# A change to a kernel

A Trainium2 kernel in raw Bass. Each change is traced through the code before it is run; then its result is given, and at the end why.

## The inputs

From the reference program:

~~~python
kernel_name = 'mk_prb_d1_jaxref_r8_a0e742'
~~~

The reference program's inputs, by name, type and shape:

~~~text
L0_attn_X: float32 [8, 256, 128]
L0_attn_W_q: float32 [128, 128]
L0_attn_W_k: float32 [128, 128]
L0_attn_W_v: float32 [128, 128]
L0_attn_b_q: float32 [128]
L0_attn_b_k: float32 [128]
L0_attn_b_v: float32 [128]
L0_ffn_Wqkv: float32 [6, 128, 3072]
L0_ffn_q_scale: float32 [6, 64]
L0_ffn_k_scale: float32 [6, 64]
L0_ffn_Wo: float32 [6, 1024, 128]
L0_ffn_ln_g: float32 [6, 128]
L0_ffn_ln_b: float32 [6, 128]
L0_ffn_W1: float32 [6, 128, 682]
L0_ffn_b1: float32 [6, 682]
L0_ffn_W2: float32 [6, 341, 128]
L0_ffn_b2: float32 [6, 128]
~~~

## The kernel

This version passes the check below. Parts that the changes do not touch are left out, as marked.

~~~python
from contextlib import ExitStack
import concourse.bass as bass
import numpy as np
from concourse import mybir
F32 = mybir.dt.float32
F32R = mybir.dt.float32r
BF16 = mybir.dt.bfloat16
ALU = mybir.AluOpType
ACT = mybir.ActivationFunctionType
AX = mybir.AxisListType
P = 128
SEQS, LEN = 8, 256
TILES = LEN // P
DEPTH, HEADS, DH, WIN = 6, 16, 64, 32
INNER = HEADS * DH
HD = DH // 2
PAIRS = HEADS // 2
HID = int(P * 4 * 2 / 3)
HCH = 3
HLAST = HID - 2 * P
STEPS = DEPTH * SEQS
CH = 512
CHH = CH // DH
QKV = 3 * INNER
WLOADS = 6
WCH = QKV // CH
MASKED = -1.0e30
DEEP = 4
QK_BANK, V_BANK = (2, 0, 1, 2, 0, 2, 0, 2), (1, 0, 1, 1)
EPS = 1e-5
def nth(per, n, e):
    return max(0, n * per + e)
def live(n):
    return 0 <= n < STEPS
def program(nc, X, Wq, Wk, Wv, bq, bk, bv, Wqkv, q_scale, k_scale, Wo, ln_g, ln_b, W1, b1, W2, b2,
            rot_base, masks, ident_f, out):
    ctx = ExitStack()
    with ctx:
        def sb(name, cols, dt=F32):
            return ctx.enter_context(nc.sbuf_tensor(name, [P, cols], dt))
        def sem(name):
            return ctx.enter_context(nc.semaphore(name))
        def sems(name, k):
            return [sem(f"{name}{i}") for i in range(k)]
        ident = sb("ident", P)
        identh = sb("identh", P, BF16)
        mask = sb("mask", 4 * 64, BF16)
        maskf = sb("maskf", 4 * 64)
        x_tok = sb("x_tok", SEQS * TILES * P)
        acc = sb("acc", SEQS * TILES * P)
        w_new = sb("w_new", QKV)
        w_hi = sb("w_hi", QKV, F32R)
        w_lo = sb("w_lo", QKV, F32R)
        w_o = sb("w_o", 2 * PAIRS * P)
        w_1 = sb("w_1", 2 * 2 * HID)
        w_2 = sb("w_2", 2 * HCH * P)
        b_1 = sb("b_1", 2 * HCH * DEPTH)
        gain = sb("gain", DEPTH)
        shift = sb("shift", DEPTH)
        rbase = sb("rbase", 4 * TILES * DH)
        scales = sb("scales", 2 * DEPTH * DH)
        rtab = sb("rtab", DEPTH * 4 * TILES * DH)
        xin = sb("xin", 2 * TILES * P)
        xs = sb("xs", 2 * TILES * P)
        x_hi = sb("x_hi", 2 * LEN, F32R)
        x_lo = sb("x_lo", 2 * LEN, F32R)
        sq = sb("sq", 2 * CH)
        t1 = sb("t1", 2 * CH)
        t2 = sb("t2", 2 * CH)
        rot = sb("rot", TILES * 4 * CH)
        n2 = sb("n2", TILES * 2 * HEADS)
        n2c = sb("n2c", TILES * 2 * HEADS)
# ... lines 73 to 79 left out
        eps = sb("eps", TILES)
        qt = sb("qt", PAIRS * LEN)
        kt = sb("kt", PAIRS * (WIN + LEN))
        v = sb("v", TILES * INNER)
        vb = sb("vb", TILES * INNER)
        es = sb("es", 2 * CH)
        m8 = sb("m8", 2 * PAIRS)
        s8 = sb("s8", 2 * PAIRS)
        r8 = sb("r8", 2 * PAIRS)
        pz = sb("pz", 2 * PAIRS * P)
        ot = sb("ot", PAIRS * LEN)
        stat = sb("stat", TILES * 6)
        mv = sb("mv", TILES * 2)
# ... lines 93 to 95 left out
        xg = sb("xg", LEN)
        gt = sb("gt", HCH * LEN)
        ht = sb("ht", HCH * LEN)
        place = 0
        def early(cols):
            nonlocal place
            place += cols
            return rot[:, place - cols:place]
        aw = early(3 * P)
        abv = early(P)
        axin = early(LEN)
        ax = early(LEN)
        aq = early(LEN)
        ak = early(LEN)
        av = early(2 * LEN)
        aprob = early(TILES * LEN)
        apt = early(TILES * LEN)
        abq = sb("abq", 2)
        st0 = sb("st0", SEQS * TILES * 6)
        mv0 = sb("mv0", SEQS * TILES * 2)
        ve0 = sb("ve0", SEQS * TILES)
        rs0 = sb("rs0", SEQS * TILES)
        am2 = sb("am2", TILES)
        as2 = sb("as2", TILES)
        ar2 = sb("ar2", TILES)
        bank = [ctx.enter_context(nc.psum_tensor(f"bank{i}", [P, CH], F32)) for i in range(8)]
        pQ = bank[0:3]
        pT, pS, pP, pO, pF = bank[3:8]
        s_const = sem("s_const")
        s_x = sem("s_x")
        s_wq = sem("s_wq")
        s_wh = sems("s_wh", WCH)
        s_wl = sems("s_wl", WCH)
        s_w = sem("s_w")
        s_zero = sem("s_zero")
        s_rbase = sem("s_rbase")
        s_x0 = sem("s_x0")
        s_xready = sem("s_xready")
        s_xin = sems("s_xin", 2)
        s_xt = sem("s_xt")
        s_xh = sem("s_xh")
        s_xl = sem("s_xl")
        s_qk = sem("s_qk")
        s_vp = sems("s_vp", 4)
        s_sq = sem("s_sq")
        s_rot = sem("s_rot")
# ... lines 142 to 148 left out
        s_rn = sem("s_rn")
        s_sc = sems("s_sc", 8)
        s_qt = sems("s_qt", 8)
        s_qte = sems("s_qte", 8)
        s_v = sems("s_v", 4)
        s_vb = sems("s_vb", TILES)
        s_s = sem("s_s")
        s_max = sem("s_max")
# ... lines 157 to 184 left out
        s_out = sem("s_out")
        def layer(n):
            return n // SEQS
        def par(n):
            return (n // SEQS) % 2
        def tokens(t, n, T, k=1):
            o = (n % SEQS) * (TILES * P) + T * P
            return t[:, o:o + k * P]
        def buffer(t, n, w):
            return t[:, (n % 2) * w:(n % 2 + 1) * w]
        def width(j):
            return P if j < HCH - 1 else HLAST
        def heads(a):
            return a.rearrange("p (h c) -> p h c", c=DH)
        def table(n, kind, T):
            off = layer(n) * (4 * TILES * DH) + (kind * TILES + T) * DH
            return rtab[:, off:off + DH]
        def over(a, k, w):
            return a.unsqueeze(2).to_broadcast([P, k, w])
        qt3 = qt[:, :].rearrange("p (a t) -> p a t", a=PAIRS)
        kt3 = kt[:, :].rearrange("p (a t) -> p a t", a=PAIRS)
        pz4 = pz[:, :].rearrange("p (b s c) -> p b s c", b=2, s=2)
        pz5 = pz[:, :].rearrange("p (b s h q) -> p b s h q", b=2, s=2, h=HEADS)
        ot6 = ot[:, :].rearrange("p (a t s l q) -> p a t s l q", a=PAIRS, t=TILES, s=2, l=2)
        def some(s):
            return 0 <= s < SEQS
        block = ctx.enter_context(nc.Block())
        @block.sync
        def _(sp):
            sp.dma_start(acc[:, :].rearrange("p (s t c) -> p s t c", s=SEQS, t=TILES),
                         X.rearrange("s (t p) c -> p s t c", p=P)).then_inc(s_x, 16)
            for dst, src in ((ident[:, :], ident_f), (maskf[:, :], masks),
                             (rbase[:, :], rot_base),
                             (aw[:, 0:P], Wq), (aw[:, P:2 * P], Wk), (aw[:, 2 * P:3 * P], Wv),
                             (abq[:, 0:1], bq.rearrange("(p a) -> p a", a=1)),
                             (abq[:, 1:2], bk.rearrange("(p a) -> p a", a=1)),
                             (abv[:, :], bv.partition_broadcast(P)),
                             (scales[:, 0:DEPTH * DH], q_scale.rearrange("l c -> (l c)").partition_broadcast(P)),
                             (scales[:, DEPTH * DH:], k_scale.rearrange("l c -> (l c)").partition_broadcast(P)),
                             ):
                sp.dma_start(dst, src).then_inc(s_const, 16)
            for dst, src in ((gain, ln_g), (shift, ln_b)):
                sp.dma_start(dst[:, :], src.rearrange("l c -> c l"), allow_slow_non_contiguous=True)\
                  .then_inc(s_const, 16)
            def weights(l):
                p = l % 2
                sp.wait_ge(s_w, max(0, l - 1) * 16 * WLOADS)
                sp.dma_start(w_o[:, p * PAIRS * P:(p + 1) * PAIRS * P].rearrange("p (a c) -> p a c", a=PAIRS),
                             Wo[l * INNER:(l + 1) * INNER, :].rearrange("(a p) c -> p a c", p=P)).then_inc(s_w, 16)
                sp.dma_start(w_1[:, p * 2 * HID:(p + 1) * 2 * HID], W1[l * P:(l + 1) * P, :]).then_inc(s_w, 16)
                for j in range(HCH):
                    rows = width(j)
                    o = (p * HCH + j) * P
                    sp.dma_start(w_2[0:rows, o:o + P], W2[l * HID + j * P:l * HID + j * P + rows, :])\
                      .then_inc(s_w, 16)
                o = (p * HCH + HCH - 1) * P
                sp.dma_start(w_2[HLAST:HLAST + 1, o:o + P], b2[l:l + 1, :]).then_inc(s_w, 16)
            def qkv_weights(l):
                for c in range(WCH):
                    sp.wait_ge(s_wl[c], l)
                sp.dma_start(w_new[:, :], Wqkv[l * P:(l + 1) * P, :]).then_inc(s_wq, 16)
            qkv_weights(0)
            for half in range(2):
                for j in range(HCH):
                    o, c = (half * HCH + j) * DEPTH, half * HID + j * P
                    sp.dma_start(b_1[0:width(j), o:o + DEPTH], b1[:, c:c + width(j)].rearrange("l c -> c l"),
                                 allow_slow_non_contiguous=True).then_inc(s_const, 16)
            weights(0)
            weights(1)
            qkv_weights(1)
            def shifted(n, dst, signal):
                src = tokens(x_tok, n, 0, TILES).rearrange("p (t c) -> p t c", t=TILES)
                dst = buffer(dst, n, LEN).rearrange("p (t c) -> p t c", t=TILES)
                h = P // 2
                sp.dma_start(dst[16:P, :, h:], src[15:P - 1, :, h:]).then_inc(signal, 16)
                sp.dma_start(dst[1:16, :, h:], src[0:15, :, h:]).then_inc(signal, 16)
                sp.dma_start(dst[0:1, 1, h:], src[P - 1:P, 0, h:]).then_inc(signal, 16)
                sp.dma_start(dst[:, :, 0:h], src[:, :, 0:h]).then_inc(signal, 16)
            def load_x(n):
                if n < SEQS:
                    sp.wait_ge(s_x0, n + 1)
                else:
                    sp.wait_ge(s_xready, n - SEQS + 1)
                sp.wait_ge(s_xt, nth(1, n, -1))
                shifted(n, xin, s_xin[n % 2])
            def load_xs(n):
                sp.wait_ge(s_mid, nth(TILES, n, TILES))
                sp.wait_ge(s_xn, nth(1, n, -1))
                shifted(n, xs, s_xs[n % 2])
            def copy_v0(n):
                for c in range(2):
                    sp.wait_ge(s_v[c], n + 1)
                sp.wait_ge(s_av, nth(4, n - 1, 2))
                sp.dma_start(vb[WIN:P, 0:INNER], v[0:P - WIN, 0:INNER]).then_inc(s_vb[0], 16)
            def copy_v1(n):
                for c in range(4):
                    sp.wait_ge(s_v[c], n + 1)
                sp.wait_ge(s_av, nth(4, n - 1, 4))
                sp.dma_start(vb[0:WIN, INNER:], v[P - WIN:P, 0:INNER]).then_inc(s_vb[1], 16)
                sp.dma_start(vb[WIN:P, INNER:], v[0:P - WIN, INNER:]).then_inc(s_vb[1], 16)
            def later_weights(n):
                if n % SEQS == 0 and 0 < n // SEQS < DEPTH - 1:
                    l = n // SEQS + 1
                    sp.wait_ge(s_xready, n)
                    weights(l)
                    qkv_weights(l)
            sp.wait_ge(s_zero, 2)
            def iteration(n):
                if live(n - 5):
                    later_weights(n - 5)
                if live(n - 3):
                    copy_v1(n - 3)
                if live(n - 1):
                    load_x(n - 1)
                if live(n - 3):
                    copy_v0(n - 3)
                if live(n - 4):
                    load_xs(n - 4)
            for n in range(STEPS + DEEP):
                iteration(n)
            sp.wait_ge(s_fin, 1)
            sp.dma_start(out.rearrange("s (t p) c -> p s t c", p=P),
                         acc[:, :].rearrange("p (s t c) -> p s t c", s=SEQS, t=TILES)).then_inc(s_out, 16)
            sp.wait_ge(s_out, 16)
        NCONST = 19
        @block.gpsimd
        def _(pool):
            g = nc.gpsimd
# ... lines 313 to 318 left out
            g.memset(kt[:, :], 0.0).then_inc(s_zero, 1)
            pool.wait_ge(s_l0, 2 * SEQS * TILES)
            g.tensor_scalar(ve0[:, :].unsqueeze(2), mv0[:, :].rearrange("p (k a) -> p k a", a=2)[:, :, 1:2],
                            EPS, 1.0, ALU.add, ALU.mult).then_inc(s_l0p, 1)
            pool.wait_ge(s_l0p, 1)
            g.tensor_tensor(rs0[:, :], ve0[:, :], minus_half[:, 0:SEQS * TILES], ALU.pow).then_inc(s_l0p, 1)
            pool.wait_ge(s_const, 16 * NCONST)
            rt = rtab[:, :].rearrange("p (l k t c) -> p l k t c", l=DEPTH, k=4, t=TILES)
            rb = rbase[:, :].rearrange("p (k t c) -> p k t c", k=4, t=TILES)
            sc = scales[:, :].rearrange("p (z l c) -> p z l c", z=2, l=DEPTH)
            for z in range(2):
                for T in range(TILES):
                    g.tensor_tensor(rt[:, :, 2 * z, T, :], sc[:, z],
                                    rb[:, 2 * z, T, :].unsqueeze(1).to_broadcast([P, DEPTH, DH]), ALU.mult)
                    for h in range(2):
                        last = g.tensor_tensor(
                            rt[:, :, 2 * z + 1, T, h * HD:(h + 1) * HD], sc[:, z, :, (1 - h) * HD:(2 - h) * HD],
                            rb[:, 2 * z + 1, T, h * HD:(h + 1) * HD].unsqueeze(1).to_broadcast([P, DEPTH, HD]),
                            ALU.mult)
            last.then_inc(s_rbase, 1)
            def split_lo(l, c):
                pool.wait_ge(s_wh[c], l + 1)
                w = slice(c * CH, (c + 1) * CH)
                g.tensor_tensor(w_lo[:, w], w_new[:, w], w_hi[:, w].bitcast(F32), ALU.subtract).then_inc(s_wl[c], 1)
            def next_lo(n, c):
                if n % SEQS == SEQS - 1 and n < STEPS - 1:
                    split_lo(layer(n) + 1, c)
            def add(n, i):
                pool.wait_ge(s_rot, nth(8, n, i + 1))
                pool.wait_ge(s_qt[i], n)
                b = (i % 2) * CH
                g.tensor_tensor(rot[:, i * CH:(i + 1) * CH], t1[:, b:b + CH], t2[:, b:b + CH], ALU.add)\
                 .then_inc(s_add, 1)
            def scale(n, i):
                T, m = i // 4, i % 4
                pool.wait_ge(s_add, nth(8, n, i + 1))
                pool.wait_ge(s_rn, nth(TILES, n, T + 1))
                c = heads(rot[:, i * CH:(i + 1) * CH])
                r = rnorm[:, T * 2 * HEADS + m * CHH:T * 2 * HEADS + (m + 1) * CHH]
                g.tensor_tensor(c, c, over(r, CHH, DH), ALU.mult).then_inc(s_sc[i], 1)
            def divide(n, u):
                pool.wait_ge(s_rec, nth(4, n, u + 1))
                e = heads(es[:, (u % 2) * CH:(u % 2 + 1) * CH])
                g.tensor_tensor(e, e, over(r8[:, (u % 2) * PAIRS:(u % 2 + 1) * PAIRS], PAIRS, DH), ALU.mult)\
                 .then_inc(s_p, 1)
            def deviation(n):
                pool.wait_ge(s_mv, 2 * n + 2)
                g.tensor_tensor(ve[:, :].unsqueeze(2), mv[:, :].rearrange("p (k a) -> p k a", a=2)[:, :, 1:2],
                                eps[:, :].unsqueeze(2), ALU.add).then_inc(s_ve, 1)
                pool.wait_ge(s_ve, n + 1)
                g.tensor_tensor(rstd[:, :], ve[:, :], minus_half[:, 0:TILES], ALU.pow).then_inc(s_rstd, 1)
            def normalise(n):
                pool.wait_ge(s_rstd, n + 1)
                pool.wait_ge(s_xnt, n)
                x = buffer(xs, n, LEN)
                for T in range(TILES):
                    last = g.tensor_scalar(xn[:, T * P:(T + 1) * P], x[:, T * P:(T + 1) * P], mv[:, 2 * T:2 * T + 1],
                                           rstd[:, T:T + 1], ALU.subtract, ALU.mult)
                last.then_inc(s_xn, 1)
            for c in range(WCH):
                split_lo(0, c)
            def iteration(n):
                if live(n - 4):
                    deviation(n - 4)
                if live(n - 1):
                    add(n - 1, 3)
                if live(n - 2):
                    divide(n - 2, 0)
                if live(n - 4):
                    normalise(n - 4)
                if live(n - 1):
                    next_lo(n - 1, 0)
                    add(n - 1, 4)
                if live(n - 2):
                    next_lo(n - 2, 5)
                if live(n - 1):
                    scale(n - 1, 1)
                    next_lo(n - 1, 1)
                    scale(n - 1, 3)
                    scale(n - 1, 0)
                if live(n - 2):
                    divide(n - 2, 1)
                    next_lo(n - 2, 4)
                if live(n - 1):
                    scale(n - 1, 2)
                    next_lo(n - 1, 2)
                    add(n - 1, 5)
                    next_lo(n - 1, 3)
                    scale(n - 1, 4)
                    add(n - 1, 6)
                if live(n - 2):
                    divide(n - 2, 2)
                if live(n - 1):
                    scale(n - 1, 6)
                    scale(n - 1, 5)
                    add(n - 1, 7)
                if live(n - 2):
                    divide(n - 2, 3)
                if live(n - 1):
                    scale(n - 1, 7)
                if live(n):
                    add(n, 0)
                    add(n, 1)
                    add(n, 2)
            for n in range(STEPS + DEEP):
                iteration(n)
        @block.scalar
        def _(act):
# ... lines 427 to 429 left out
            def first_copy_p(s):
                act.wait_ge(s_a["pt"], nth(1, s, 1))
                act.wait_ge(s_a["o"], nth(1, s - 1, 1))
                a.activation(apt[:, :], pP[:, :], ACT.Copy).then_inc(s_a["pte"], 1)
            def first_copy_x(s):
                act.wait_ge(s_a["t"], nth(1, s, 1))
                act.wait_ge(s_a["qkv"], nth(3, s - 1, 3))
                a.activation(ax[:, :], pT[:, 0:LEN], ACT.Copy).then_inc(s_a["x"], 1)
            def first_bias(s):
                act.wait_ge(s_a["qkv"], nth(3, s, 1))
                act.wait_ge(s_a["s"], nth(1, s - 1, 1))
                a.activation(aq[:, :], pQ[0][:, 0:LEN], ACT.Identity, bias=abq[:, 0:1]).then_inc(s_a["q"], 1)
                act.wait_ge(s_a["qkv"], nth(3, s, 2))
                a.activation(ak[:, :], pQ[1][:, 0:LEN], ACT.Identity, bias=abq[:, 1:2]).then_inc(s_a["k"], 1)
            def first_exps(s):
                act.wait_ge(s_a["neg"], nth(1, s, 1))
                act.wait_ge(s_a["pt"], nth(1, s - 1, 1))
                act.wait_ge(s_a["rec"], nth(1, s - 1, 1))
                for T in range(TILES):
                    a.activation(aprob[:, T * LEN:(T + 1) * LEN], pS[:, T * LEN:(T + 1) * LEN], ACT.Exp,
                                 scale=float(P) ** -0.5, bias=am2[:, T:T + 1],
                                 accum_out=as2[:, T:T + 1]).then_inc(s_a["exp"], 1)
            def first_attention(s):
                if some(s - 1):
                    first_copy_p(s - 1)
                if some(s + 1):
                    first_copy_x(s + 1)
                if some(s):
                    first_exps(s)
                if some(s + 1):
                    first_bias(s + 1)
            def split_hi(l, c):
                act.wait_ge(s_wq, 16 * (l + 1))
                if l:
                    if c < 4:
                        act.wait_ge(s_qk, nth(8, l * SEQS - 1, 4 + c + 1))
                    else:
                        act.wait_ge(s_vp[c - 2], l * SEQS)
                a.activation(w_hi[:, c * CH:(c + 1) * CH], w_new[:, c * CH:(c + 1) * CH], ACT.Copy).then_inc(s_wh[c], 1)
            def next_hi(n, c):
                if n % SEQS == SEQS - 1 and n < STEPS - 1:
                    split_hi(layer(n) + 1, c)
            for s in range(-1, SEQS + 1):
                first_attention(s)
                if 0 <= s < WCH:
                    split_hi(0, s)
            def exp_and_log():
                a.add_instruction(mybir.InstLoadActFuncSet(name=nc.get_next_instruction_name(),
                                                           engine=mybir.EngineType.Activation, act_func_set_id=6))
            def take_x(n):
                act.wait_ge(s_xt, n + 1)
                act.wait_ge(s_qk, nth(8, n - 1, 0))
                act.wait_ge(s_vp[3], nth(1, n, -1))
                a.activation(buffer(x_hi, n, LEN), pT[:, 0:LEN], ACT.Copy).then_inc(s_xh, 1)
            def square(n, i):
                act.wait_ge(s_qk, nth(8, n, i + 1))
                act.wait_ge(s_n2, nth(8, n, i - 1))
                a.activation(sq[:, (i % 2) * CH:(i % 2 + 1) * CH], pQ[QK_BANK[i]][:, :], ACT.Square)\
                 .then_inc(s_sq, 1)
            def copy_v(n, k):
                T = k // 2
                act.wait_ge(s_vp[k], n + 1)
                act.wait_ge(s_av, nth(4, n - 1, 2 * T + 1))
                act.wait_ge(s_vb[1], 32 * n)
                if T == 0:
                    act.wait_ge(s_vb[0], 16 * n)
                a.activation(v[:, k * CH:(k + 1) * CH], pQ[V_BANK[k]][:, :], ACT.Copy).then_inc(s_v[k], 1)
            def take_qk(n, i):
                T, m = i // 4, i % 4
                act.wait_ge(s_qt[i], n + 1)
                act.wait_ge(s_s, nth(4, n - 1, (1 if T == 0 and m < 2 else 3) + 1))
                pr = slice(4 * (m % 2), 4 * (m % 2) + 4)
                if m < 2:
                    dst = qt3[:, pr, T * P:(T + 1) * P]
                else:
                    dst = kt3[:, pr, WIN + T * P:WIN + (T + 1) * P]
                a.activation(dst, pT[:, :].rearrange("p (a t) -> p a t", a=4), ACT.Copy).then_inc(s_qte[i], 1)
            def norms(T):
                return slice(T * 2 * HEADS, (T + 1) * 2 * HEADS)
            def guard(n, T):
                act.wait_ge(s_n2, nth(8, n, 4 * T + 4))
                act.wait_ge(s_newton, nth(TILES, n - 1, T + 1))
                a.activation(n2c[:, norms(T)], n2[:, norms(T)], ACT.Relu, bias=tiny[:, 0:1]).then_inc(s_n2c, 1)
            def logarithm(n, T):
                act.wait_ge(s_n2c, nth(TILES, n, T + 1))
                a.activation(logs[:, norms(T)], n2c[:, norms(T)], ACT.Ln, bias=tiny[:, 1:2]).then_inc(s_log, 1)
            def first_root(n, T):
                act.wait_ge(s_log, nth(TILES, n, T + 1))
                act.wait_ge(s_rn, nth(TILES, n - 1, T + 1))
                a.activation(root[:, norms(T)], logs[:, norms(T)], ACT.Exp, scale=-0.5).then_inc(s_root, 1)
            def half_square(n, T):
                act.wait_ge(s_root, nth(TILES, n, T + 1))
                act.wait_ge(s_newton, nth(TILES, n - 1, T + 1))
                a.activation(half_sq[:, norms(T)], root[:, norms(T)], ACT.Square, scale=0.5 ** 0.5)\
                 .then_inc(s_half, 1)
            def exps(n, u):
                act.wait_ge(s_sub, nth(4, n, u + 1))
                e = es[:, (u % 2) * CH:(u % 2 + 1) * CH]
                a.activation(e, e, ACT.Exp, scale=8.0).then_inc(s_exp, 1)
            def take_p(n, u):
                act.wait_ge(s_pt, nth(4, n, u + 1))
                act.wait_ge(s_av, nth(4, n, u - 1))
                for s in range(2):
                    r = slice(64 * s, 64 * s + 64)
                    a.activation(pz4[r, u % 2, s, :], pP[r, :], ACT.Copy).then_inc(s_pte, 1)
            def take_o(n, u):
                T, al = u // 2, 1 - u % 2
                act.wait_ge(s_av, nth(4, n, u + 1))
                act.wait_ge(s_wo, nth(TILES, n - 1, T + 1))
                a.activation(ot6[:, :, T, :, al, :], pO[:, :].rearrange("p (a s q) -> p a s q", a=PAIRS, s=2),
                             ACT.Copy).then_inc(s_ot, 1)
            def affine(n):
                act.wait_ge(s_xnt, n + 1)
                act.wait_ge(s_hid, nth(HCH, n - 1, HCH))
                l = layer(n)
                a.activation(xg[:, :], pF[:, 0:LEN], ACT.Identity, bias=shift[:, l:l + 1], scale=gain[:, l:l + 1])\
                 .then_inc(s_xg, 1)
            def gelu(n, j):
                act.wait_ge(s_hid, nth(HCH, n, j + 1))
                act.wait_ge(s_hm, nth(HCH, n - 1, j + 1))
                w, o = width(j), (HCH + j) * DEPTH + layer(n)
                a.activation(gt[0:w, j * LEN:(j + 1) * LEN], pF[0:w, LEN:2 * LEN], ACT.Gelu, bias=b_1[0:w, o:o + 1])\
                 .then_inc(s_gg, 1)
                if j == HCH - 1:
                    exp_and_log()
            exp_and_log()
            def iteration(n):
                if live(n - 2):
                    exps(n - 2, 3)
                if live(n - 1):
                    copy_v(n - 1, 0)
                if live(n):
                    take_x(n)
                if live(n - 2):
                    take_o(n - 2, 0)
                if live(n - 1):
                    copy_v(n - 1, 1)
                if live(n - 4):
                    gelu(n - 4, 0)
                if live(n):
                    square(n, 0)
# ... lines 571 to 585 left out
                    square(n, 3)
                if live(n - 2):
                    take_o(n - 2, 2)
                if live(n - 4):
                    gelu(n - 4, 2)
                if live(n - 1):
                    exps(n - 1, 0)
                if live(n):
                    square(n, 4)
                    next_hi(n, 0)
                    guard(n, 0)
                    logarithm(n, 0)
                if live(n - 1):
                    take_qk(n - 1, 7)
                if live(n - 2):
                    take_p(n - 2, 3)
                if live(n - 1):
                    exps(n - 1, 1)
                if live(n):
                    first_root(n, 0)
                if live(n - 1):
                    copy_v(n - 1, 3)
                    next_hi(n - 1, 5)
                if live(n):
                    half_square(n, 0)
                    square(n, 5)
                    next_hi(n, 1)
                if live(n - 1):
                    take_p(n - 1, 0)
                if live(n - 2):
                    take_o(n - 2, 3)
                if live(n - 1):
                    copy_v(n - 1, 2)
                    next_hi(n - 1, 4)
                if live(n):
                    square(n, 6)
                    next_hi(n, 2)
                    take_qk(n, 1)
                if live(n - 1):
                    exps(n - 1, 2)
                if live(n):
                    square(n, 7)
                    next_hi(n, 3)
                if live(n - 3):
                    affine(n - 3)
                if live(n):
                    take_qk(n, 3)
                    guard(n, 1)
                    logarithm(n, 1)
                    first_root(n, 1)
                    half_square(n, 1)
                    take_qk(n, 0)
# ... lines 638 to 640 left out
                if live(n):
                    take_qk(n, 4)
            for n in range(STEPS + DEEP):
                iteration(n)
        @block.vector
        def _(dve):
# ... lines 647 to 659 left out
            def first_normalise(s):
                for k in range(TILES * s, TILES * (s + 1)):
                    last = d.tensor_scalar(x_tok[:, k * P:(k + 1) * P], acc[:, k * P:(k + 1) * P],
                                           mv0[:, 2 * k:2 * k + 1], rs0[:, k:k + 1], ALU.subtract, ALU.mult)
                last.then_inc(s_x0, 1)
            def first_take_in(s):
                dve.wait_ge(s_x0, nth(1, s, 1))
                dve.wait_ge(s_a["t"], nth(1, s - 1, 1))
                d.tensor_copy(axin[:, :], x_tok[:, bass.ds(s * LEN, LEN)]).then_inc(s_a["xin"], 1)
            def first_maxima(s):
                dve.wait_ge(s_a["s"], nth(1, s, 1))
                dve.wait_ge(s_a["exp"], nth(2, s - 1, 2))
                d.tensor_reduce(am2[:, :], pS[:, :].rearrange("p (t k) -> p t k", t=TILES), op=ALU.max, axis=AX.X)\
                 .then_inc(s_a["max"], 1)
                dve.wait_ge(s_a["max"], nth(1, s, 1))
                d.tensor_scalar(am2[:, :], am2[:, :], -float(P) ** -0.5, None, ALU.mult).then_inc(s_a["neg"], 1)
            def first_bias(s):
                dve.wait_ge(s_a["qkv"], nth(3, s, 3))
                dve.wait_ge(s_a["o"], nth(1, s - 2, 1))
                d.tensor_tensor(av[:, bass.ds((s % 2) * LEN, LEN)].rearrange("p (t c) -> p t c", t=TILES),
                                pF[:, 0:LEN].rearrange("p (t c) -> p t c", t=TILES),
                                abv[:, :].unsqueeze(1).to_broadcast([P, TILES, P]), ALU.add).then_inc(s_a["v"], 1)
            def first_add(s):
                dve.wait_ge(s_a["rec"], nth(1, s, 1))
                dve.wait_ge(s_a["o"], nth(1, s, 1))
                for T in range(TILES):
                    o = acc[:, bass.ds(s * LEN + T * P, P)]
                    last = d.scalar_tensor_tensor(out=o, in0=pO[:, T * P:(T + 1) * P], scalar=ar2[:, T:T + 1],
                                                  in1=o, op0=ALU.mult, op1=ALU.add)
                last.then_inc(s_a["done"], 1)
            def first_reciprocals(s):
                dve.wait_ge(s_a["exp"], nth(2, s, 2))
                dve.wait_ge(s_a["done"], nth(1, s - 1, 1))
                d.reciprocal(ar2[:, :], as2[:, :]).then_inc(s_a["rec"], 1)
            def first_attention(s):
                if some(s):
                    first_maxima(s)
                if some(s + 2):
                    first_take_in(s + 2)
                if some(s + 1):
                    first_bias(s + 1)
                if some(s - 1):
                    first_add(s - 1)
                if some(s):
                    first_reciprocals(s)
# ... lines 705 to 714 left out
            def rest(n):
                dve.wait_ge(s_xh, n + 1)
                d.tensor_tensor(buffer(x_lo, n, LEN), pT[:, 0:LEN], buffer(x_hi, n, LEN).bitcast(F32), ALU.subtract)\
                 .then_inc(s_xl, 1)
# ... lines 719 to 730 left out
            def squares(n, i):
                T, m, b = i // 4, i % 4, (i % 2) * CH
                dve.wait_ge(s_sq, nth(8, n, i + 1))
                dve.wait_ge(s_n2c, nth(TILES, n - 1, T + 1))
                d.tensor_reduce(n2[:, T * 2 * HEADS + m * CHH:T * 2 * HEADS + (m + 1) * CHH],
                                heads(sq[:, b:b + CH]), op=ALU.add, axis=AX.X).then_inc(s_n2, 1)
            def norms(T):
                return slice(T * 2 * HEADS, (T + 1) * 2 * HEADS)
            def newton_half(n, T):
                dve.wait_ge(s_half, nth(TILES, n, T + 1))
                d.scalar_tensor_tensor(out=newton[:, norms(T)], in0=n2c[:, norms(T)], scalar=1e-24,
                                       in1=half_sq[:, norms(T)], op0=ALU.add, op1=ALU.mult).then_inc(s_newton, 1)
            def newton_root(n, T):
                dve.wait_ge(s_newton, nth(TILES, n, T + 1))
                for i in range(4 * T, 4 * T + 4):
                    dve.wait_ge(s_sc[i], n)
                d.scalar_tensor_tensor(out=rnorm[:, norms(T)], in0=newton[:, norms(T)], scalar=1.5,
                                       in1=root[:, norms(T)], op0=ALU.subtract, op1=ALU.mult).then_inc(s_rn, 1)
            def eight(t, u):
                return t[:, (u % 2) * PAIRS:(u % 2 + 1) * PAIRS]
            def maxima(n, u):
                dve.wait_ge(s_s, nth(4, n, u + 1))
                d.tensor_reduce(eight(m8, u), heads(pS[:, :]), op=ALU.max, axis=AX.X).then_inc(s_max, 1)
            def less_max(n, u):
                dve.wait_ge(s_max, nth(4, n, u + 1))
                dve.wait_ge(s_pt, nth(4, n, u - 1))
                d.tensor_tensor(heads(es[:, (u % 2) * CH:(u % 2 + 1) * CH]), heads(pS[:, :]),
                                over(eight(m8, u), PAIRS, DH), ALU.subtract).then_inc(s_sub, 1)
            def sums(n, u):
                dve.wait_ge(s_exp, nth(4, n, u + 1))
                d.tensor_reduce(eight(s8, u), heads(es[:, (u % 2) * CH:(u % 2 + 1) * CH]), op=ALU.add, axis=AX.X)\
                 .then_inc(s_sum, 1)
            def reciprocals(n, u):
                dve.wait_ge(s_sum, nth(4, n, u + 1))
                d.reciprocal(eight(r8, u), eight(s8, u)).then_inc(s_rec, 1)
            def middle(n, T):
                dve.wait_ge(s_wo, nth(TILES, n, T + 1))
                o = tokens(x_tok, n, T)
                d.tensor_tensor(o, pO[:, 0:P], o, ALU.add).then_inc(s_mid, 1)
            def stats(n):
                dve.wait_ge(s_xs[n % 2], 64 * (n // 2) + 64)
                x = buffer(xs, n, LEN)
                for T in range(TILES):
                    d.bn_stats(stat[:, T * 6:(T + 1) * 6], x[:, T * P:(T + 1) * P]).then_inc(s_st, 1)
            def moments(n):
                dve.wait_ge(s_st, 2 * n + 2)
                dve.wait_ge(s_xn, n)
                for T in range(TILES):
                    d.bn_aggr(mv[:, T * 2:(T + 1) * 2], stat[:, T * 6:(T + 1) * 6]).then_inc(s_mv, 1)
            def gated(n, j):
                dve.wait_ge(s_gg, nth(HCH, n, j + 1))
                dve.wait_ge(s_down, n)
                w, o, c = width(j), j * DEPTH + layer(n), slice(j * LEN, (j + 1) * LEN)
                d.scalar_tensor_tensor(out=ht[0:w, c], in0=pF[0:w, 0:LEN], scalar=b_1[0:w, o:o + 1], in1=gt[0:w, c],
                                       op0=ALU.add, op1=ALU.mult).then_inc(s_hm, 1)
            def finish(n):
                dve.wait_ge(s_down, n + 1)
                o = tokens(x_tok, n, 0, TILES)
                d.tensor_tensor(o, pF[:, 0:LEN], o, ALU.add).then_inc(s_xready, 1)
# ... lines 790 to 863 left out
            for n in range(STEPS + DEEP):
                iteration(n)
            dve.wait_ge(s_xready, STEPS)
            d.tensor_tensor(acc[:, :], acc[:, :], x_tok[:, :], ALU.add).then_inc(s_fin, 1)
        @block.tensor
        def _(pe):
            t = nc.tensor
            def mm(o, l, r, start=True, stop=True):
                return t.matmul(o, l, r, start=start, stop=stop, skip_group_check=True)
# ... lines 873 to 882 left out
            def first_turn_x(s):
                pe.wait_ge(s_a["xin"], nth(1, s, 1))
                pe.wait_ge(s_a["x"], nth(1, s - 1, 1))
                for T in range(TILES):
                    last = t.transpose(pT[:, T * P:(T + 1) * P], axin[:, T * P:(T + 1) * P], ident[:, :])
                last.then_inc(s_a["t"], 1)
            def first_scores(s):
                pe.wait_ge(s_a["q"], nth(1, s, 1))
                pe.wait_ge(s_a["k"], nth(1, s, 1))
                pe.wait_ge(s_a["exp"], nth(2, s - 1, 2))
                for T in range(TILES):
                    last = mm(pS[:, T * LEN:(T + 1) * LEN], aq[:, T * P:(T + 1) * P], ak[:, :])
                last.then_inc(s_a["s"], 1)
# ... lines 896 to 914 left out
            def first_attention(s):
                if some(s - 1):
                    first_turn_p(s - 1)
                if some(s + 1):
                    first_turn_x(s + 1)
                if some(s):
                    first_scores(s)
                if some(s + 1):
                    first_project(s + 1)
                if some(s - 1):
                    first_values(s - 1)
# ... lines 926 to 929 left out
            pe.wait_ge(s_a["done"], SEQS)
            pe.wait_ge(s_w, 2 * 16 * WLOADS)
            def freed(*uses):
                for signal, per, n, e in uses:
                    if live(n):
                        pe.wait_ge(signal, nth(per, n, e))
                        return
            def take_in(n):
                pe.wait_ge(s_xin[n % 2], 64 * (n // 2) + 64)
                x = buffer(xin, n, LEN)
                for T in range(TILES):
                    last = t.transpose(pT[:, T * P:(T + 1) * P], x[:, T * P:(T + 1) * P], ident[:, :])
                last.then_inc(s_xt, 1)
            def product(n, o, T, c):
                x, w = slice(T * P, (T + 1) * P), slice(c * CH, (c + 1) * CH)
                hi, lo = buffer(x_hi, n, LEN), buffer(x_lo, n, LEN)
                mm(o[:, :], hi[:, x], w_hi[:, w], stop=False)
                mm(o[:, :], hi[:, x], w_lo[:, w], start=False, stop=False)
                return mm(o[:, :], lo[:, x], w_hi[:, w], start=False)
            def project(n, i):
                pe.wait_ge(s_xl, n + 1)
                if i < 4:
                    pe.wait_ge(s_wl[i], layer(n) + 1)
                product(n, pQ[QK_BANK[i]], i // 4, i % 4).then_inc(s_qk, 1)
            def project_v(n, k):
                pe.wait_ge(s_xl, n + 1)
                if k < 2:
                    pe.wait_ge(s_wl[4 + k], layer(n) + 1)
                product(n, pQ[V_BANK[k]], k // 2, 4 + k % 2).then_inc(s_vp[k], 1)
            def turn_qk(n, i):
                pe.wait_ge(s_sc[i], n + 1)
                for k in range(4):
                    last = t.transpose(pT[:, k * P:(k + 1) * P], rot[:, i * CH + k * P:i * CH + (k + 1) * P],
                                       ident[:, :])
                last.then_inc(s_qt[i], 1)
            def scores(n, u):
                T, al = u // 2, 1 - u % 2
                for i in range(0 if u < 2 else 2, 4 * T + 4):
                    pe.wait_ge(s_qte[i], n + 1)
                first = int(T == 0 and al == 0)
                mm(pS[:, :], identh[:, :],
                   mask[:, first * 128:first * 128 + 128].unsqueeze(1).to_broadcast([P, PAIRS // 2, 128]),
                   stop=False)
                for half in range(PAIRS // 2):
                    for s in range(2):
                        w = 4 * T + al + 2 * s
                        c = half * 128 + s * 64
                        for odd in range(2):
                            pair = 2 * half + odd
                            for hh in range(2):
                                r, o = 64 * hh, 64 * odd + 32 * hh
                                last = mm(pS[o:o + WIN, c:c + 64],
                                          qt3[r:r + DH, pair, WIN * w:WIN * w + WIN],
                                          kt3[r:r + DH, pair, WIN * w:WIN * w + 64],
                                          start=False, stop=half == PAIRS // 2 - 1)
                last.then_inc(s_s, 1)
            def turn_p(n, u):
                pe.wait_ge(s_p, nth(4, n, u + 1))
                for k in range(4):
                    c = (u % 2) * CH + k * P
                    last = t.transpose(pP[:, k * P:(k + 1) * P], es[:, c:c + P], ident[:, :])
                last.then_inc(s_pt, 1)
            def values(n, u):
# ... lines 993 to 997 left out
                else:
                    pe.wait_ge(s_vb[T], (32 if T else 16) * (n + 1))
                src = v if al else vb
                for h in range(HEADS):
# ... lines 1002 to 1006 left out
            def project_out(n, T):
                pe.wait_ge(s_w, (layer(n) + 1) * 16 * WLOADS)
                pe.wait_ge(s_ot, nth(4, n, 2 * T + 2))
                for pair in range(PAIRS):
                    w = (par(n) * PAIRS + pair) * P
                    last = mm(pO[:, 0:P], ot[:, pair * LEN + T * P:pair * LEN + (T + 1) * P], w_o[:, w:w + P],
                              start=pair == 0, stop=pair == PAIRS - 1)
                last.then_inc(s_wo, 1)
            def turn_normal(n):
                pe.wait_ge(s_xn, n + 1)
                for T in range(TILES):
                    last = t.transpose(pF[:, T * P:(T + 1) * P], xn[:, T * P:(T + 1) * P], ident[:, :])
                last.then_inc(s_xnt, 1)
            def hidden(n, j):
                pe.wait_ge(s_xg, n + 1)
                for half in range(2):
                    w = (par(n) * 2 + half) * HID + j * P
                    last = mm(pF[0:width(j), half * LEN:(half + 1) * LEN], w_1[:, w:w + width(j)], xg[:, :])
                last.then_inc(s_hid, 1)
            def down(n):
                pe.wait_ge(s_hm, nth(HCH, n, HCH))
                for T in range(TILES):
                    for j in range(HCH):
# ... lines 1030 to 1175 left out
_INS = ["X", "W_q", "W_k", "W_v", "b_q", "b_k", "b_v"]
_FFN = ["Wqkv", "q_scale", "k_scale", "Wo", "ln_g", "ln_b", "W1", "b1", "W2", "b2"]
_FLAT = {"Wqkv": (DEPTH * P, QKV), "Wo": (DEPTH * INNER, P), "W1": (DEPTH * P, 2 * HID), "W2": (DEPTH * HID, P)}
def kernel(**inputs):
# ... lines 1180 to 1190 left out
    args = [nc.dram_tensor(n, a.shape, mybir.dt.from_np(a.dtype), kind="ExternalInput").ap()
            for n, a in arrays.items()]
    out = nc.dram_tensor("out", (SEQS, LEN, P), F32, kind="ExternalOutput").ap()
# ... lines 1194 to 1197 left out
~~~

## The check

Each version is built for the chip and then run in the instruction-level simulator with its race detector on. The run must end, and the outputs must be finite and agree with the reference within bounds. A version can fail by a data race, a semaphore race, a deadlock, NaN or inf, wrong values, a read of memory that it has not written, or a refusal by the build. The simulator fills memory that was never written with NaN and refuses most reads of bytes that still belong to an earlier tile. The race detector takes semaphore waits and drains, with what follows from them, as order. Queue order serves between TensorE's matmuls and transposes, except in the row-tile case below; on another engine it does not order a compute instruction's write after an earlier compute instruction's read, whatever the distance. It also counts as data races, when nothing orders them, two engines on one PSUM bank and 32-partition quadrant, reads included; two matmuls from different row tiles of one tiling mode into one bank and quadrant; and two Pool instructions in which different Q7 cores both read or both write the same 16 partitions, the cores being counted from each operand's start partition. A wait on an engine's compute instruction covers its earlier compute instructions. Most reads of SBUF or PSUM bytes last written under another tensor's name are refused, padding included.

## Change 1, to the kernel above

~~~diff
--- before.py
+++ after.py
@@ -26,6 +26,7 @@
 WCH = QKV // CH
 MASKED = -1.0e30
 DEEP = 4
+SPLIT_FROM = 1
 QK_BANK, V_BANK = (2, 0, 1, 2, 0, 2, 0, 2), (1, 0, 1, 1)
 EPS = 1e-5
 def nth(per, n, e):
@@ -49,16 +50,14 @@
         x_tok = sb("x_tok", SEQS * TILES * P)
         acc = sb("acc", SEQS * TILES * P)
         w_new = sb("w_new", QKV)
-        w_hi = sb("w_hi", QKV, F32R)
-        w_lo = sb("w_lo", QKV, F32R)
+        w_hi = sb("w_hi", 2 * QKV, F32R)
+        w_lo = sb("w_lo", 2 * QKV, F32R)
         w_o = sb("w_o", 2 * PAIRS * P)
         w_1 = sb("w_1", 2 * 2 * HID)
         w_2 = sb("w_2", 2 * HCH * P)
         b_1 = sb("b_1", 2 * HCH * DEPTH)
         gain = sb("gain", DEPTH)
         shift = sb("shift", DEPTH)
-        rbase = sb("rbase", 4 * TILES * DH)
-        scales = sb("scales", 2 * DEPTH * DH)
         rtab = sb("rtab", DEPTH * 4 * TILES * DH)
         xin = sb("xin", 2 * TILES * P)
         xs = sb("xs", 2 * TILES * P)
@@ -110,6 +109,8 @@
         av = early(2 * LEN)
         aprob = early(TILES * LEN)
         apt = early(TILES * LEN)
+        scales = early(2 * DEPTH * DH)
+        rbase = gt[:, 0:4 * TILES * DH]
         abq = sb("abq", 2)
         st0 = sb("st0", SEQS * TILES * 6)
         mv0 = sb("mv0", SEQS * TILES * 2)
@@ -124,8 +125,8 @@
         s_const = sem("s_const")
         s_x = sem("s_x")
         s_wq = sem("s_wq")
-        s_wh = sems("s_wh", WCH)
-        s_wl = sems("s_wl", WCH)
+        s_wh = sem("s_wh")
+        s_wl = sem("s_wl")
         s_w = sem("s_w")
         s_zero = sem("s_zero")
         s_rbase = sem("s_rbase")
@@ -226,22 +227,25 @@
             for dst, src in ((gain, ln_g), (shift, ln_b)):
                 sp.dma_start(dst[:, :], src.rearrange("l c -> c l"), allow_slow_non_contiguous=True)\
                   .then_inc(s_const, 16)
-            def weights(l):
+            def weights(l, part):
                 p = l % 2
-                sp.wait_ge(s_w, max(0, l - 1) * 16 * WLOADS)
-                sp.dma_start(w_o[:, p * PAIRS * P:(p + 1) * PAIRS * P].rearrange("p (a c) -> p a c", a=PAIRS),
-                             Wo[l * INNER:(l + 1) * INNER, :].rearrange("(a p) c -> p a c", p=P)).then_inc(s_w, 16)
-                sp.dma_start(w_1[:, p * 2 * HID:(p + 1) * 2 * HID], W1[l * P:(l + 1) * P, :]).then_inc(s_w, 16)
-                for j in range(HCH):
+                if part == 0:
+                    sp.wait_ge(s_w, max(0, l - 1) * 16 * WLOADS)
+                    sp.dma_start(w_o[:, p * PAIRS * P:(p + 1) * PAIRS * P].rearrange("p (a c) -> p a c", a=PAIRS),
+                                 Wo[l * INNER:(l + 1) * INNER, :].rearrange("(a p) c -> p a c", p=P)).then_inc(s_w, 16)
+                elif part == 1:
+                    sp.dma_start(w_1[:, p * 2 * HID:(p + 1) * 2 * HID], W1[l * P:(l + 1) * P, :]).then_inc(s_w, 16)
+                elif part < 5:
+                    j = part - 2
                     rows = width(j)
                     o = (p * HCH + j) * P
                     sp.dma_start(w_2[0:rows, o:o + P], W2[l * HID + j * P:l * HID + j * P + rows, :])\
                       .then_inc(s_w, 16)
-                o = (p * HCH + HCH - 1) * P
-                sp.dma_start(w_2[HLAST:HLAST + 1, o:o + P], b2[l:l + 1, :]).then_inc(s_w, 16)
+                else:
+                    o = (p * HCH + HCH - 1) * P
+                    sp.dma_start(w_2[HLAST:HLAST + 1, o:o + P], b2[l:l + 1, :]).then_inc(s_w, 16)
             def qkv_weights(l):
-                for c in range(WCH):
-                    sp.wait_ge(s_wl[c], l)
+                sp.wait_ge(s_wl, l * WCH)
                 sp.dma_start(w_new[:, :], Wqkv[l * P:(l + 1) * P, :]).then_inc(s_wq, 16)
             qkv_weights(0)
             for half in range(2):
@@ -249,8 +253,9 @@
                     o, c = (half * HCH + j) * DEPTH, half * HID + j * P
                     sp.dma_start(b_1[0:width(j), o:o + DEPTH], b1[:, c:c + width(j)].rearrange("l c -> c l"),
                                  allow_slow_non_contiguous=True).then_inc(s_const, 16)
-            weights(0)
-            weights(1)
+            for l in range(2):
+                for part in range(WLOADS):
+                    weights(l, part)
             qkv_weights(1)
             def shifted(n, dst, signal):
                 src = tokens(x_tok, n, 0, TILES).rearrange("p (t c) -> p t c", t=TILES)
@@ -283,15 +288,20 @@
                 sp.dma_start(vb[0:WIN, INNER:], v[P - WIN:P, 0:INNER]).then_inc(s_vb[1], 16)
                 sp.dma_start(vb[WIN:P, INNER:], v[0:P - WIN, INNER:]).then_inc(s_vb[1], 16)
             def later_weights(n):
-                if n % SEQS == 0 and 0 < n // SEQS < DEPTH - 1:
-                    l = n // SEQS + 1
+                l, k = n // SEQS + 1, n % SEQS
+                if n < SEQS or l >= DEPTH:
+                    return
+                if k == 0:
                     sp.wait_ge(s_xready, n)
-                    weights(l)
+                if k < 3:
+                    weights(l, 2 * k)
+                    weights(l, 2 * k + 1)
+            def later_qkv(n):
+                l, k = n // SEQS + 2, n % SEQS
+                if k == SEQS - 1 and l < DEPTH:
                     qkv_weights(l)
             sp.wait_ge(s_zero, 2)
             def iteration(n):
-                if live(n - 5):
-                    later_weights(n - 5)
                 if live(n - 3):
                     copy_v1(n - 3)
                 if live(n - 1):
@@ -300,6 +310,10 @@
                     copy_v0(n - 3)
                 if live(n - 4):
                     load_xs(n - 4)
+                if live(n - 5):
+                    later_weights(n - 5)
+                if live(n - 2):
+                    later_qkv(n - 2)
             for n in range(STEPS + DEEP):
                 iteration(n)
             sp.wait_ge(s_fin, 1)
@@ -337,11 +351,12 @@
                             ALU.mult)
             last.then_inc(s_rbase, 1)
             def split_lo(l, c):
-                pool.wait_ge(s_wh[c], l + 1)
-                w = slice(c * CH, (c + 1) * CH)
-                g.tensor_tensor(w_lo[:, w], w_new[:, w], w_hi[:, w].bitcast(F32), ALU.subtract).then_inc(s_wl[c], 1)
-            def next_lo(n, c):
-                if n % SEQS == SEQS - 1 and n < STEPS - 1:
+                pool.wait_ge(s_wh, l * WCH + c + 1)
+                f, w = slice(c * CH, (c + 1) * CH), slice((l % 2) * QKV + c * CH, (l % 2) * QKV + (c + 1) * CH)
+                g.tensor_tensor(w_lo[:, w], w_new[:, f], w_hi[:, w].bitcast(F32), ALU.subtract).then_inc(s_wl, 1)
+            def next_lo(n):
+                c = n % SEQS - SPLIT_FROM
+                if 0 <= c < WCH and layer(n) < DEPTH - 1:
                     split_lo(layer(n) + 1, c)
             def add(n, i):
                 pool.wait_ge(s_rot, nth(8, n, i + 1))
@@ -387,23 +402,18 @@
                 if live(n - 4):
                     normalise(n - 4)
                 if live(n - 1):
-                    next_lo(n - 1, 0)
                     add(n - 1, 4)
-                if live(n - 2):
-                    next_lo(n - 2, 5)
                 if live(n - 1):
                     scale(n - 1, 1)
-                    next_lo(n - 1, 1)
                     scale(n - 1, 3)
                     scale(n - 1, 0)
                 if live(n - 2):
                     divide(n - 2, 1)
-                    next_lo(n - 2, 4)
+                if live(n - 1):
+                    next_lo(n - 1)
                 if live(n - 1):
                     scale(n - 1, 2)
-                    next_lo(n - 1, 2)
                     add(n - 1, 5)
-                    next_lo(n - 1, 3)
                     scale(n - 1, 4)
                     add(n - 1, 6)
                 if live(n - 2):
@@ -460,14 +470,18 @@
                     first_bias(s + 1)
             def split_hi(l, c):
                 act.wait_ge(s_wq, 16 * (l + 1))
-                if l:
+                if l > 1:
+                    last = (l - 1) * SEQS - 1
                     if c < 4:
-                        act.wait_ge(s_qk, nth(8, l * SEQS - 1, 4 + c + 1))
+                        act.wait_ge(s_qk, nth(8, last, 4 + c + 1))
                     else:
-                        act.wait_ge(s_vp[c - 2], l * SEQS)
-                a.activation(w_hi[:, c * CH:(c + 1) * CH], w_new[:, c * CH:(c + 1) * CH], ACT.Copy).then_inc(s_wh[c], 1)
-            def next_hi(n, c):
-                if n % SEQS == SEQS - 1 and n < STEPS - 1:
+                        for k in range(2):
+                            act.wait_ge(s_vp[c - 4 + 2 * k], last + 1)
+                f, w = slice(c * CH, (c + 1) * CH), slice((l % 2) * QKV + c * CH, (l % 2) * QKV + (c + 1) * CH)
+                a.activation(w_hi[:, w], w_new[:, f], ACT.Copy).then_inc(s_wh, 1)
+            def next_hi(n):
+                c = n % SEQS - SPLIT_FROM
+                if 0 <= c < WCH and layer(n) < DEPTH - 1:
                     split_hi(layer(n) + 1, c)
             for s in range(-1, SEQS + 1):
                 first_attention(s)
@@ -592,7 +606,6 @@
                     exps(n - 1, 0)
                 if live(n):
                     square(n, 4)
-                    next_hi(n, 0)
                     guard(n, 0)
                     logarithm(n, 0)
                 if live(n - 1):
@@ -605,27 +618,23 @@
                     first_root(n, 0)
                 if live(n - 1):
                     copy_v(n - 1, 3)
-                    next_hi(n - 1, 5)
                 if live(n):
                     half_square(n, 0)
                     square(n, 5)
-                    next_hi(n, 1)
                 if live(n - 1):
                     take_p(n - 1, 0)
                 if live(n - 2):
                     take_o(n - 2, 3)
                 if live(n - 1):
                     copy_v(n - 1, 2)
-                    next_hi(n - 1, 4)
+                    next_hi(n - 1)
                 if live(n):
                     square(n, 6)
-                    next_hi(n, 2)
                     take_qk(n, 1)
                 if live(n - 1):
                     exps(n - 1, 2)
                 if live(n):
                     square(n, 7)
-                    next_hi(n, 3)
                 if live(n - 3):
                     affine(n - 3)
                 if live(n):
@@ -941,20 +950,21 @@
                     last = t.transpose(pT[:, T * P:(T + 1) * P], x[:, T * P:(T + 1) * P], ident[:, :])
                 last.then_inc(s_xt, 1)
             def product(n, o, T, c):
-                x, w = slice(T * P, (T + 1) * P), slice(c * CH, (c + 1) * CH)
+                w0 = (layer(n) % 2) * QKV + c * CH
+                x, w = slice(T * P, (T + 1) * P), slice(w0, w0 + CH)
                 hi, lo = buffer(x_hi, n, LEN), buffer(x_lo, n, LEN)
                 mm(o[:, :], hi[:, x], w_hi[:, w], stop=False)
                 mm(o[:, :], hi[:, x], w_lo[:, w], start=False, stop=False)
                 return mm(o[:, :], lo[:, x], w_hi[:, w], start=False)
             def project(n, i):
                 pe.wait_ge(s_xl, n + 1)
-                if i < 4:
-                    pe.wait_ge(s_wl[i], layer(n) + 1)
+                if n % SEQS == 0:
+                    pe.wait_ge(s_wl, layer(n) * WCH + i % 4 + 1)
                 product(n, pQ[QK_BANK[i]], i // 4, i % 4).then_inc(s_qk, 1)
             def project_v(n, k):
                 pe.wait_ge(s_xl, n + 1)
-                if k < 2:
-                    pe.wait_ge(s_wl[4 + k], layer(n) + 1)
+                if n % SEQS == 0:
+                    pe.wait_ge(s_wl, layer(n) * WCH + 4 + k % 2 + 1)
                 product(n, pQ[V_BANK[k]], k // 2, 4 + k % 2).then_inc(s_vp[k], 1)
             def turn_qk(n, i):
                 pe.wait_ge(s_sc[i], n + 1)
~~~

### Trace

1. The diff, hunk by hunk.
   - Adds `SPLIT_FROM = 1`.
   - Doubles `w_hi` and `w_lo` to `2 * QKV` columns. The `rbase` and `scales` tensors go.
   - `scales` becomes a slice of `rot`, and `rbase` a slice of `gt`.
   - `s_wh` and `s_wl` become single semaphores.
   - `weights(l, part)` is cut into six parts; `qkv_weights` waits `s_wl >= l * WCH`.
   - The opening calls loop over the parts.
   - `later_weights` is spread over three steps, `later_qkv` is new, and both come last in the SP iteration.
   - Pool: `split_lo` uses slot `l % 2`, and one `next_lo(n - 1)` per iteration stands before `scale(n - 1, 2)`.
   - ACT: `split_hi` uses slot `l % 2`, and one `next_hi(n - 1)` stands after `copy_v(n - 1, 2)`.
   - PE: `product` picks the slot, and the `s_wl` waits happen only at `n % SEQS == 0`.

2. Space, in 4-byte columns.
   - ident, identh, mask, maskf: 576. x_tok and acc: 4096, giving 4672. w_new: 3072, giving 7744. w_hi and w_lo: 12288, giving 20032.
   - w_o 2048, w_1 1364, w_2 768, b_1 36, gain and shift 12, giving 24260. rtab 3072, xin/xs/x_hi/x_lo 2048, sq/t1/t2 3072, rot 4096, giving 36548.
   - n2, n2c, eps: 130. qt 2048, kt 2304, v and vb 4096, es 1024, m8/s8/r8 48, pz and ot 4096, stat and mv 16, giving 50310.
   - xg, gt, ht 1792, and the small `abq`..`ar2` group 168, giving 52270 columns, or 209080 bytes.
   - The unprinted tensors by use are five of 64 columns (rnorm, logs, root, half_sq, newton), tiny 2, minus_half at least 16, xn 256, ve and rstd 4. That is about 598 columns, or 2392 bytes, for a total near 211472. The Trainium skill's SBUF page puts usable space at about 208 KiB, which is 212992. The sum fits by roughly 1.5 KiB, though the left-out declarations keep this from being exact.

3. Can `scales` overrun `rot`? The earlier `early` slices take 384+128+256+256+256+256+512+512+512 = 3072 columns. `scales` takes 768, ending at 3840 of 4096. `rbase` takes 512 of `gt`'s 768. Both are written by the constant DMAs, under the parent tensor's name, and `pool.wait_ge(s_const, 16 * NCONST)` with 11+2+6 = 19 precedes the reads.

4. Does a later write to `rot` race with Pool's own reads of `scales`? `add(0, 6)` writes columns 3072:3584, and queue order does not order this. It first waits `s_rot` 7, which the vector engine raises after reading `rtab`. The `s_rbase` wait guarding that read is in a left-out part. `gt` is first rewritten by `gelu(0, 0)`, further down the same chain through `s_hid`. Nothing printed breaks this order.

5. `w_new` reuse: `qkv_weights(2)` waits `s_wl >= 12`. That covers all six Pool reads of layer 1, each of which waited for its ACT read through `s_wh`. `s_wq` then stands at 32, with no DMA of that stream in flight, so the wait for 48 has one meaning.

6. Slot reuse: `split_hi(2, c)` writes slot 0, last read by layer 0. `last = 7`, so the waits are `s_qk >= 56 + 4 + c + 1`, the T=1 product of chunk c. For c=4 they are `s_vp[0]` and `s_vp[2]` >= 8, and for c=5 `s_vp[1]` and `s_vp[3]`. Layer 1 goes into the untouched slot 1 and needs none. `w_lo` inherits the order through `s_wh`. For l=5 the slot is 1 and `last` is 31, the end of layer 3.

7. PE counts: at n=8, `project(8, 0)` waits `s_wl >= 7` and `project_v(8, 1)` waits 12. Each matches its chunk, since Pool raises `s_wl` in chunk order. Later n in the layer follow on the same engine.

8. `weights(l, part)`: l=2 starts at n=8 with the `s_xready >= 8` wait for k=0. Parts 0..5 go out over k=0,1,2, six increments as before. PE's wait for layer 2 is 18 × 16 = 288, and n=10 comes well before n=16.

9. Can the new places of `next_lo` and `next_hi` be served in order? The first trip has c=0, so n % 8 = 1. Pool reaches `next_lo(1)` in its iteration 2, and `split_lo(1, 0)` waits `s_wh >= 1 * 6 + 0 + 1 = 7`. ACT raised `s_wh` to 6 in the opening loop (s=0..5). The seventh increment is `split_hi(1, 0)`, called by `next_hi(n - 1)` in ACT iteration 2.

10. What does ACT need before that? ACT iteration 1 ends with `if live(n): take_qk(n, 4)`, here `take_qk(1, 4)`. It waits `s_qt[4] >= 2`. The second increment of `s_qt[4]` comes from `turn_qk(1, 4)` on PE, which begins with `pe.wait_ge(s_sc[4], 2)`. `s_sc[4]` is raised only by Pool's `scale(n, 4)`, and `scale(1, 4)` is in Pool iteration 2.

11. Where in Pool iteration 2 is it? The order is `add(1, 4)`, `scale(1, 1)`, `scale(1, 3)`, `scale(1, 0)`, `divide(0, 1)`, `next_lo(1)`, `scale(1, 2)`, `add(1, 5)`, `scale(1, 4)`. So `scale(1, 4)` stands behind `next_lo(1)`, on a queue that the skill calls strict FIFO. The cycle is: Pool at `s_wh >= 7` → ACT `split_hi(1, 0)` → ACT `take_qk(1, 4)` → PE `turn_qk(1, 4)` → Pool `scale(1, 4)` → Pool `next_lo(1)`.

12. Does the old code contain the same cycle? Its Pool `next_lo(n - 1, 0)` paired with ACT `next_hi(n, 0)`, one ACT iteration earlier and ahead of `take_qk(n, 4)`. Its chunks 4 and 5 used `next_hi(n - 1, ...)` but also `next_lo(n - 2, ...)`, a Pool iteration later. The new pair keeps the late ACT place and moves the Pool place one iteration too early.

13. A second path agrees: ACT `take_p(1, 0)` precedes `next_hi(1)` in iteration 2. It needs `s_pt >= 5`, hence `s_p >= 5`, hence `divide(1, 0)` in Pool iteration 3. That too is behind the stuck `next_lo(1)`.

14. Weighing: indices, slots and buffer reuse hold as printed; space is tight but appears to fit. The cycle rests on printed lines only and arises on every schedule, at step 1 of 48, before any output is stored. Nothing earlier in the run is seen to fail. The forecast is a deadlock between Pool and ACT at `s_wh >= 7`.

Verdict before the run: it deadlocks (chance of passing: 2 in 100).

### Result

The version deadlocked.

~~~text
DeadlockException: Deadlock detected!
simulate(): machine quiescent with 17 timeline(s) still parked — deadlock:
  Core 0: PL waits for ACT, ACT waits for PE, PE waits for PL.
  Core 0: PL is stuck at I-1353 (TensorTensor, kernel.py:356): s_wh (Sem103) is 6 and must be >= 7. ACT I-4815 (Activation, kernel.py:481) would add 1, but comes 64 instructions after I-4715, where ACT is stuck; 29 more instructions would add to it.
  Core 0: ACT is stuck at I-4715 (EventSemaphore, just before kernel.py:520): s_qt2 (Sem140) is 1 and must be >= 2. PE I-18559 (Matmult, kernel.py:972) would add 1, but c
~~~

## Trying a fix

Steps 9 to 12 found it: Pool's `next_lo(1)` waits `s_wh` at 6 for 7 ahead of `scale(1, 2)`. ACT's wait is `s_qt2` at 1 for 2, likely left-out `take_qk(1, 2)` rather than step 10's. The message is cut before PE's wait. Pool's place must move later.

~~~diff
--- before.py
+++ after.py
@@ -410,6 +410,6 @@
                 if live(n - 2):
                     divide(n - 2, 1)
-                if live(n - 1):
-                    next_lo(n - 1)
+                if live(n - 2):
+                    next_lo(n - 2)
                 if live(n - 1):
                     scale(n - 1, 2)
~~~

`next_lo(1)` now stands in Pool iteration 3, behind `divide(1, 1)`, while `next_hi(1)` stays in ACT iteration 2: the passing kernel's pairing for chunk 4. Chunk 5 of layer 1 lands in Pool iteration 8, still before the old iteration 9, so `project_v(8, 1)` and `qkv_weights(2)` should get their count of 12. Counts and space are unchanged. The remaining risk is a fault later in the run, hidden until now, chiefly in left-out PE and vector order. Chance of passing: 90 in 100.

The patched version passed the check.

The run confirms that the edit clears the deadlock and that later layers, slots and counts hold in the simulator; it was not run on a chip. It is a cure and adds no wait. Each low split comes one Pool iteration later, giving up that lead. "Pool's place must move later" is too strong: `next_hi(n)` after `square(n, 4)` would likely serve too. That `take_qk(1, 2)` makes ACT's wait follows from the printed `take_qk` and the message; only the place of its call is left out.

## Why change 1 failed

The deciding rule, from the code and the message, is that an in-order engine cannot reach the signal its peer needs when that signal stands behind its own wait and the peer, directly or through another engine, cannot meet that wait without the signal. Before the change the passing kernel kept to it: chunks 4 and 5 paired ACT `next_hi(n - 1, ...)` with Pool `next_lo(n - 2, ...)`, and chunks 0 to 3 paired `next_hi(n, ...)` with `next_lo(n - 1, ...)`. The Trainium skill, in "TensorE: Matmul & The Clock Gate", calls ACT's queue and each Q7's strict FIFO, so a chip would hang too.

The trace in hindsight. Steps 9 to 11 decided it, and they hold in substance. Step 10 used the printed `take_qk(1, 4)`, whose wait is blocked in the same way but is met later on ACT than the one in the message. Step 13's path through `take_p(1, 0)` and `divide(1, 0)` recounts correctly and lies further on. Steps 2 and 4 leaned on left-out declarations and waits. The build went through, so space fits; the failing run had gone past step 4's `add(0, 6)`, in Pool iteration 1, but stopped too early to test the reuse of `gt` and of the weight slots, and the patched version ran through both and passed.

To carry over. When a producer and consumer call are moved between software-pipelined engine loops, write out the first trip's iteration on each queue and follow the waits ahead of the producer. None may need work that stands behind the consumer's wait.
